# A change to a kernel

A Trainium2 kernel in raw Bass. Each change is traced through the code before it is run; then its result is given, and at the end why.

## The inputs

The reference program's inputs, by name, type and shape:

~~~text
x: float32 [8, 128, 256]
ctx_2048: float32 [8, 128, 256]
g_xattn: float32 [2]
g_ffn: float32 [2]
L0_xattn_ssm_kernel: float32 [16, 256]
L0_xattn_D: float32 [16]
L0_ffn_base_W: float32 [256, 256]
L0_ffn_router_W: float32 [32, 256]
L0_ffn_A: float32 [64, 256]
L0_ffn_B: float32 [256, 64]
L0_ffn_biases: float32 [64]
L1_xattn_wq: float32 [256, 256]
L1_xattn_bq: float32 [256]
L1_xattn_wkv: float32 [512, 256]
L1_xattn_bkv: float32 [512]
L1_xattn_wp: float32 [256, 256]
L1_xattn_bp: float32 [256]
L1_ffn_gate: float32 [8, 256]
L1_ffn_expert_bias: float32 [8]
L1_ffn_w1: float32 [8, 128, 256]
L1_ffn_w2: float32 [8, 256, 128]
L1_ffn_w3: float32 [8, 128, 256]
L1_ffn_shared_w1: float32 [128, 256]
L1_ffn_shared_w2: float32 [256, 128]
L1_ffn_shared_w3: float32 [128, 256]
~~~

## The kernel

This version passes the check below. Parts that the changes do not touch are left out, as marked.

~~~python
from contextlib import ExitStack
import concourse.bass as bass
from concourse import mybir
F32 = mybir.dt.float32
BF16 = mybir.dt.bfloat16
ALU = mybir.AluOpType
ACT = mybir.ActivationFunctionType
AX = mybir.AxisListType
P = 128
VW = 32
NB = 8
DM = 256
NH0, HD0 = 16, 8
NL = DM // P
NH1, HD1 = 16, 16
NR, RP, TOPK = 64, 2, 8
NE, HID = 8, 128
GT = 4
NG = NB // GT
EPS = 1e-5
QMAX = 127.0
SMIN = 1e-8
LORA = TOPK * 16.0 / TOPK
ROUND = 1.5 * 2.0 ** 23
GONE = -3.0e38
FULL = 3.0e38
NS = 14
D_AT, BIAS_AT = 0, NH0
BV_AT = BIAS_AT + NR
BP_AT = BV_AT + DM
EB_AT = BP_AT + DM
G_AT = EB_AT + NE
ROWS = G_AT + 4
class Steps:
    def __init__(self, eng, sem):
        self.eng, self.sem, self.n = eng, sem, 0
    def mark(self, ins):
        ins.then_inc(self.sem, 1)
        self.n += 1
    def wait(self):
        self.eng.wait_ge(self.sem, self.n)
def build(nc, x, ctxr, kpad, consts, rows, cols, wff, bt, wkv, wqp, gate, w1, w3, w2, sw1, sw3, sw2, out):
    with ExitStack() as ctx:
        def sb(name, shape, dt=F32):
            return ctx.enter_context(nc.sbuf_tensor(name, shape, dt))
        def sem(name):
            return ctx.enter_context(nc.semaphore(name))
        PS = ctx.enter_context(nc.psum_tensor("PS", [P, 8, 512], F32))
        X = sb("X", [P, NB, DM])
# ... lines 50 to 54 left out
        CON = sb("CON", [P, 2 * P + 8])
        ROW = sb("ROW", [P, ROWS])
# ... lines 57 to 61 left out
        IDB = sb("IDB", [P, P], BF16)
        TG = sb("TG", [P, 4])
        MV = sb("MV", [P, NB, 2])
        ST6 = sb("ST6", [P, NB, 6])
        RS = sb("RS", [P, NB])
# ... lines 67 to 71 left out
        SWPB = sb("SWPB", [P, DM])
        BPG = sb("BPG", [P, DM])
        ONES = sb("ONES", [P, P])
        SM = sb("SM", [P, 512])
        I = CON[:, 0:P]
# ... lines 77 to 80 left out
        def carve(region, at=0):
            at = [at]
            def take(n, dt=F32):
                a = at[0]
                words = n if dt is F32 else n // 2
                at[0] += words
                v = region[:, a:a + words]
                return v if dt is F32 else v.bitcast(dt)
# ... lines 89 to 112 left out
        GW = t(NL * NE).rearrange("p (k n) -> p k n", k=NL)
        HST = t(512)
        XPB = t(NB * DM).rearrange("p (b d) -> p b d", b=NB)
# ... lines 116 to 128 left out
        AZ = t(2 * DM).rearrange("p (a d) -> p a d", a=2)
        AT_ = t(2 * DM).rearrange("p (a d) -> p a d", a=2)
# ... lines 131 to 134 left out
        O = t(2 * DM).rearrange("p (a d) -> p a d", a=2)
        OT_ = t(2 * DM).rearrange("p (a d) -> p a d", a=2)
        OQ = t(2 * DM, BF16).rearrange("p (a d) -> p a d", a=2)
        OQT = t(2 * DM, BF16).rearrange("p (a k n) -> p a k n", a=2, k=NL)
# ... lines 139 to 144 stand in the diff
        t = carve(R2, R2A)
# ... lines 146 to 166 stand in the diff
        gates = sem("gates")
        rstd0 = sem("rstd0")
        z0 = sem("z0")
# ... lines 170 to 183 left out
        ktr, kev = sem("ktr"), sem("kev")
        vtr, vev = sem("vtr"), sem("vev")
        isum = sem("isum")
        x1 = sem("x1")
        f_ln, f_rs, f_z = sem("f_ln"), sem("f_rs"), sem("f_z")
        f_tr, f_zt, f_mm = sem("f_tr"), sem("f_zt"), sem("f_mm")
        f_ex, f_rt, f_mt, f_me, f_lo, x2 = (sem("f_ex"), sem("f_rt"), sem("f_mt"), sem("f_me"), sem("f_lo"),
                                            sem("x2"))
        ones_s = sem("ones_s")
        v_ones = sem("v_ones")
        xpb = sem("xpb")
        a_ln, a_rs, a_z, a_zq = sem("a_ln"), sem("a_rs"), sem("a_z"), sem("a_zq")
        a_tr, a_zt, a_mm, a_q0, a_qt, a_q = (sem("a_tr"), sem("a_zt"), sem("a_mm"), sem("a_q0"), sem("a_qt"),
                                             sem("a_q"))
        a_s, a_mx, a_sub, a_et, a_ex, a_pv = (sem("a_s"), sem("a_mx"), sem("a_sub"), sem("a_et"), sem("a_ex"),
                                              sem("a_pv"))
        o_pe, o_nt = sem("o_pe"), sem("o_nt")
        o_n, o_q, o_tr, o_ev, o_mm, o_y, x3 = (sem("o_n"), sem("o_q"), sem("o_tr"), sem("o_ev"), sem("o_mm"),
# ... lines 202 to 214 stand in the diff
        def dve_sums(n):
            return n % 4 == 3
        def products(eng, a, h):
# ... lines 218 to 224 left out
        def _(sp):
            sp.dma_start(CT[:, :, :, :], ctxr).then_inc(L["ctx"], 16)
            for n in range(len(TC) - 1):
                lo, hi = TC[n], TC[n + 1]
                src = bass.AP(kpad.tensor, lo * 384, [[1, P], [384, hi - lo], [1, 2 * P]])
                sp.dma_start(T[:, lo:hi, :], src).then_inc(L["k%d" % n], 16)
            sp.dma_start(WKV[:, :, :], wkv).then_inc(L["wkv"], 16)
# ... lines 232 to 242 left out
        def _(pool):
# ... lines 244 to 267 left out
            for name, dst, src in (("w1", W1, w1), ("w3", W3, w3), ("w2", W2, w2)):
                pool.dma_start(dst, src).then_inc(L[name], 16)
            pool.wait_ge(prep, PREP)
            def block_keys(b):
                if b == 0:
                    pool.wait_ge(kev, 2)
                if b == GT:
                    pool.wait_ge(kev, 2 * NG)
                if b >= 2:
                    pool.wait_ge(a_s, 2 * (b - 1))
                for c in range(2):
                    nc.gpsimd.tensor_tensor(KBD[:, b % 2, 8 * c:8 * c + 8, :],
                                            KT[:, c, b, :].unsqueeze(1).to_broadcast([P, 8, P]),
                                            MASK.unsqueeze(2).to_broadcast([P, 8, P]), ALU.mult).then_inc(kbd, 1)
# ... lines 282 to 302 stand in the diff
            act.dma_start(CON[:, :], consts).then_inc(L["con"], 16)
            act.dma_start(ROW[:, :], rows.to_broadcast([P, ROWS])).then_inc(L["row"], 16)
            act.dma_start(COL[:, :], cols).then_inc(L["col"], 16)
            act.dma_start(WQP[:, :, :], wqp).then_inc(L["wqp"], 16)
            act.wait_ge(L["row"], 16)
            nc.scalar.activation(TG[:, :], ROW[:, G_AT:G_AT + 4], ACT.Tanh).then_inc(gates, 1)
            nc.scalar.preload_act_table_set("natural_log_exp_and_others")
            act.wait_ge(ones_s, 2)
            def rstd(sem_in, count, lo, hi, done, base):
                act.wait_ge(sem_in, count)
                nc.scalar.activation(LNV[:, lo:hi], MV[:, lo:hi, 1:2].rearrange("p a b -> p (a b)"), ACT.Ln,
                                     bias=EPSC[:, 0:1]).then_inc(done, 1)
                act.wait_ge(done, base + 1)
                nc.scalar.activation(RS[:, lo:hi], LNV[:, lo:hi], ACT.Exp, scale=-0.5).then_inc(done, 1)
# ... lines 317 to 327 left out
            def keys_out(u):
                g, c = divmod(u, 2)
                act.wait_ge(ktr, u + 1)
                nc.scalar.activation(KT[:, c, GT * g:GT * g + GT, :],
                                     PS[:, 4, :].rearrange("p (b m) -> p b m", b=GT),
                                     ACT.Identity, bias=COL[:, 2 + c:3 + c]).then_inc(kev, 1)
            def f_rstd(b):
                rstd(f_ln, 2 * (b + 1), b, b + 1, f_rs, 2 * b)
            def f_evac(b):
                act.wait_ge(f_tr, b + 1)
                nc.scalar.copy(FZT[:, b % 2, :, :],
                               PS[:, 2 + b % 2, 0:DM].rearrange("p (k n) -> p k n", k=NL)
                               ).then_inc(f_zt, 1)
            def f_exp(b):
                act.wait_ge(f_mm, b + 1)
                nc.scalar.activation(FE[:, b % 2, :], PS[:, 6 + b % 2, 0:32], ACT.Exp, scale=-1.0
                                     ).then_inc(f_ex, 1)
            def f_mev(b):
# ... lines 346 to 362 stand in the diff
                act.wait_ge(a_z, 5 * (b + 1))
                nc.scalar.activation(AQ[:, b % 2, :], AT_[:, b % 2, :], ACT.Copy, bias=-ROUND).then_inc(a_zq, 1)
            def a_zt_(b):
                act.wait_ge(a_tr, b + 1)
                nc.scalar.copy(AQT[:, b % 2, :, :],
                               PS[:, 6, 0:P].bitcast(BF16).rearrange("p (k n) -> p k n", k=NL)).then_inc(a_zt, 1)
            def a_q0_(b):
                act.wait_ge(a_mm, b + 1)
                nc.scalar.activation(Q0[:, b % 2, :], PS[:, 6, P:P + DM], ACT.Copy, scale=AS[:, b:b + 1]
                                     ).then_inc(a_q0, 1)
            def a_q_(b):
                act.wait_ge(a_qt, b + 1)
                for c in range(2):
                    nc.scalar.activation(AQH[:, b % 2, c, :], PS[:, 6, P * c:P * c + P], ACT.Identity,
                                         bias=COL[:, c:c + 1], scale=WS[:, c:c + 1]).then_inc(a_q, 1)
            def a_exp(b, k):
                act.wait_ge(a_et, 4 * b + k + 1)
                nc.scalar.activation(ET[:, b % 2, 4 * k:4 * k + 4, :],
                                     PS[:, 4 + k % 2, :].rearrange("p (h n) -> p h n", h=4), ACT.Exp
                                     ).then_inc(a_ex, 1)
            def o_pe_(b):
                act.wait_ge(a_pv, b + 1)
                nc.scalar.copy(OTS[:, b % 2, :], PS[:, 7, :]).then_inc(o_pe, 1)
# ... lines 386 to 450 stand in the diff
            st = Steps(dve, ln0)
            st_z = Steps(dve, z0)
            def toeplitz(h):
                if h in TC:
                    dve.wait_ge(L["k%d" % TC.index(h)], 16)
                V_.scalar_tensor_tensor(T[:, h, 0:P], J, ROW[:, D_AT + h:D_AT + h + 1], T[:, h, 0:P],
                                        ALU.mult, ALU.add).then_inc(toep, 1)
# ... lines 458 to 537 left out
            def values_out(b):
                if b == 0:
                    dve.wait_ge(v_ones, 2)
                dve.wait_ge(vtr, b + 1)
                V_.tensor_tensor(V[:, b, :, 0:16], PS[:, 5, 0:DM].rearrange("p (h d) -> p h d", h=NH1),
                                 ROW[:, BV_AT:BV_AT + DM].rearrange("p (h d) -> p h d", h=NH1), ALU.add
                                 ).then_inc(vev, 1)
            def stats(b, s):
                s.mark(V_.bn_stats(ST6[:, b, :], X[:, b, :]))
                s.wait()
                s.mark(V_.bn_aggr(MV[:, b, :], ST6[:, b, :]))
            s_ln, s_rt, s_z = Steps(dve, f_ln), Steps(dve, f_rt), Steps(dve, f_z)
            def f_x1(b):
                dve.wait_ge(isum, b + 1)
                V_.tensor_tensor(X[:, b, :], X[:, b, :], PS[:, b % 2, 0:DM], ALU.add).then_inc(x1, 1)
                dve.wait_ge(x1, b + 1)
                stats(b, s_ln)
            def f_z_(b):
                dve.wait_ge(f_rs, 2 * (b + 1))
                if b >= 2:
                    dve.wait_ge(f_tr, b - 1)
                s_z.mark(V_.tensor_scalar(FZ[:, b % 2, :], X[:, b, :], MV[:, b, 0:1], RS[:, b:b + 1],
                                          ALU.subtract, ALU.mult))
            def f_route(b):
# ... lines 562 to 570 left out
                s.wait()
                s.mark(V_.max(FM8[:, a, :], FL[:, a, :]))
                s.wait()
                s.mark(V_.match_replace(FR[:, a, :], FM8[:, a, :], FL[:, a, :], GONE))
                s.wait()
                s.mark(V_.scalar_tensor_tensor(FSP[:, a, :], FR[:, a, :], GONE, FL[:, a, :], ALU.is_equal, ALU.mult,
                                               accum_out=FSUM[:, a:a + 1]))
                s.wait()
                s.mark(V_.reciprocal(FRS[:, a:a + 1], FSUM[:, a:a + 1]))
                s.wait()
                s.mark(V_.scalar_tensor_tensor(FMG[:, a, :], PS[:, 6 + a, 32:96], FRS[:, a:a + 1],
                                               FSP[:, a, :], ALU.mult, ALU.mult))
            def f_out(b):
# ... lines 584 to 618 stand in the diff
                V_.tensor_reduce(MX1[:, b % 2, 8 * c:8 * c + 8], S4[:, 8 * c:8 * c + 8, :], AX.X, ALU.max
                                 ).then_inc(a_mx, 1)
            def a_subtract(b, c):
                a, ks = b % 2, slice(8 * c, 8 * c + 8)
                dve.wait_ge(a_mx, 2 * b + c + 1)
                if b >= 2:
# ... lines 625 to 718 stand in the diff
                        b = GT * g + j
                        V_.scalar_tensor_tensor(X[:, b, :], PS[:, j // 2, DM * (j % 2):DM * (j % 2) + DM],
                                                TG[:, 3:4], X[:, b, :], ALU.mult, ALU.add).then_inc(x4, 1)
        @block.tensor
        def _(pe):
            M = nc.tensor.matmul
            TR = nc.tensor.transpose
# ... lines 726 to 771 left out
            for w in range(2):
                for k in range(NL):
                    for c in range(2):
                        at = ((w * NL + k) * 2 + c) * 64
# ... lines 776 to 810 left out
            def f_lora(b):
                pe.wait_ge(f_me, b + 1)
                M(PS[:, 6 + b % 2, 96:352], FMT[0:NR, b % 2, :], BT[:, :], start=False, stop=True,
                  skip_group_check=True).then_inc(f_lo, 1)
            pe.wait_ge(L["wff"], 16)
            pe.wait_ge(L["bt"], 16)
            for s in range(NB + 2):
# ... lines 818 to 824 left out
                if s < 2 * NG:
                    keys(s)
                if 1 <= s <= NB:
# ... lines 828 to 839 stand in the diff
            def a_project(b):
                pe.wait_ge(a_zt, b + 1)
                for k in range(NL):
                    ins = M(PS[:, 6, P:P + DM], AQT[:, b % 2, k, :], WQI[:, 0, k, :], start=(k == 0),
                            stop=(k == NL - 1))
                ins.then_inc(a_mm, 1)
            def a_q_transpose(b):
                pe.wait_ge(a_q0, b + 1)
                for c in range(2):
                    ins = TR(PS[:, 6, P * c:P * c + P], Q0[:, b % 2, P * c:P * c + P], I)
                ins.then_inc(a_qt, 1)
            def a_scores(b, c):
                if c == 0:
                    pe.wait_ge(a_q, 2 * (b + 1))
# ... lines 854 to 859 stand in the diff
                            start=True, stop=True)
# ... lines 861 to 866 stand in the diff
                    ins = TR(PS[:, 4 + k % 2, P * h:P * h + P], SS[:, b % 2, 4 * k + h, :], I)
                ins.then_inc(a_et, 1)
# ... lines 869 to 874 stand in the diff
                            ET[:, b % 2, 4 * k + n, :], start=True, stop=True)
                if k == 3:
                    ins.then_inc(a_pv, 1)
            def o_rows(b):
                pe.wait_ge(o_pe, b + 1)
                for k in range(4):
                    ins = TR(PS[:, 7, P * k:P * k + P], OTS[:, b % 2, P * k:P * k + P], I)
# ... lines 882 to 888 stand in the diff
                ins.then_inc(o_tr, 1)
            def o_project(b):
                pe.wait_ge(o_ev, b + 1)
                for k in range(NL):
# ... lines 893 to 965 stand in the diff
                        pe.wait_ge((e_si, e_ht)[n], v - 1)
                    for k in range(NL):
                        lhs = w[:, k, e, :] if e < NE else s[:, k, :]
                        rhs = XBT[:, u % 2, k, :] if e < NE else MZT[:, g, k, :]
                        ins = M(PS[:, 2 + 2 * n + v % 2, :], lhs, rhs, start=(k == 0), stop=(k == NL - 1))
                    ins.then_inc(e_h, 1)
            def e_out(v):
                g, e = divmod(v, NE + 1)
                pe.wait_ge(e_ht, v + 1)
                if e == 0 and g >= 1:
                    pe.wait_ge(x4, GT * g)
                for j in range(GT):
                    src = HT[:, v % 2, :] if e < NE else HST
                    ins = M(PS[:, j // 2, DM * (j % 2):DM * (j % 2) + DM], src[:, P * j:P * j + P],
# ... lines 980 to 998 stand in the diff
    import concourse.bacc as bacc
    from concourse.bass_utils import run_bass_kernel_spmd
# ... lines 1001 to 1037 left out
~~~

## The check

Each version is built for the chip and then run in the instruction-level simulator with its race detector on. The run must end, and the outputs must be finite and agree with the reference within bounds. A version can fail by a data race, a semaphore race, a deadlock, NaN or inf, wrong values, a read of memory that it has not written, or a refusal by the build. The simulator fills memory that was never written with NaN and refuses most reads of bytes that still belong to an earlier tile. The race detector takes semaphore waits and drains, with what follows from them, as order. Queue order serves between TensorE's matmuls and transposes, except in the row-tile case below; on another engine it does not order a compute instruction's write after an earlier compute instruction's read, whatever the distance. It also counts as data races, when nothing orders them, two engines on one PSUM bank and 32-partition quadrant, reads included; two matmuls from different row tiles of one tiling mode into one bank and quadrant; and two Pool instructions in which different Q7 cores both read or both write the same 16 partitions, the cores being counted from each operand's start partition. A wait on an engine's compute instruction covers its earlier compute instructions. Most reads of SBUF or PSUM bytes last written under another tensor's name are refused, padding included.

## Change 1, to the kernel above

~~~diff
--- before.py
+++ after.py
@@ -139,6 +139,8 @@
         SS = t(2 * 16 * P).rearrange("p (a k m) -> p a k m", a=2, k=16)
         ET = t(2 * 16 * P).rearrange("p (a k n) -> p a k n", a=2, k=16)
         t = carve(T_R)
+        XB = t(2 * GT * DM, BF16).rearrange("p (a b d) -> p a b d", a=2, b=GT)
+        XBT = t(2 * NL * 512, BF16).rearrange("p (a k n) -> p a k n", a=2, k=NL)
         Q0 = t(2 * DM).rearrange("p (a d) -> p a d", a=2)
         Y = t(2 * DM).rearrange("p (a d) -> p a d", a=2)
         OTS = t(2 * 512).rearrange("p (a n) -> p a n", a=2)
@@ -146,21 +148,16 @@
         MX = QT[:, :, :, :].rearrange("p a b n -> p (a b n)").rearrange("p (b d) -> p b d", b=NB)
         t2 = carve(CT[:, :, :, :].rearrange("p a b n -> p (a b n)"))
         MZT = t2(NG * NL * 512).rearrange("p (g k n) -> p g k n", g=NG, k=NL)
-        XB = t(2 * GT * DM, BF16).rearrange("p (a b d) -> p a b d", a=2, b=GT)
-        XBT = t(2 * NL * 512, BF16).rearrange("p (a k n) -> p a k n", a=2, k=NL)
         HS = t(2 * 512).rearrange("p (a n) -> p a n", a=2)
         HT = t(2 * 512, BF16).rearrange("p (a n) -> p a n", a=2)
         AM, AS, AR = SM[:, 0:8], SM[:, 8:16], SM[:, 16:24]
         OM, OS, OR = SM[:, 24:32], SM[:, 32:40], SM[:, 40:48]
         MX1 = SM[:, 48:48 + 32].rearrange("p (a k) -> p a k", a=2)
         RO = SM[:, 80:80 + 32].rearrange("p (a k) -> p a k", a=2)
-        GE = SM[:, 112:112 + 16].rearrange("p (a n) -> p a n", a=2)
-        GE1 = SM[:, 128:128 + 16].rearrange("p (a n) -> p a n", a=2)
-        GS = SM[:, 144:144 + 16].rearrange("p (a n) -> p a n", a=2)
-        GM = SM[:, 160:160 + 16].rearrange("p (a n) -> p a n", a=2)
-        GR = SM[:, 176:176 + 2 * NS].rearrange("p (a n) -> p a n", a=2)
-        GL = SM[:, 208:208 + 2 * NS].rearrange("p (a n) -> p a n", a=2)
-        GG = SM[:, 240:240 + 64].rearrange("p (b n) -> p b n", b=NB)
+        take = carve(SM, 112)
+        GE, GE1, GS, GM = (take(GT * NE).rearrange("p (b n) -> p b n", b=GT) for _ in range(4))
+        GR, GL = (take(GT * NS).rearrange("p (b n) -> p b n", b=GT) for _ in range(2))
+        GG = take(NB * NE).rearrange("p (b n) -> p b n", b=NB)
         L = {n: sem("ld_" + n) for n in ("x", "ctx", "k0", "k1", "k2", "k3", "con", "row", "col", "wff", "bt", "wkv", "wqp",
                                          "gate", "w1", "w3", "w2", "sw1", "sw3", "sw2")}
         ln0 = sem("ln0")
@@ -202,13 +199,14 @@
                                                sem("o_y"), sem("x3"))
         m_ln, m_rs, m_z, m_tr, m_zt, m_gl, m_ge, m_gt = (sem("m_ln"), sem("m_rs"), sem("m_z"), sem("m_tr"),
                                                          sem("m_zt"), sem("m_gl"), sem("m_ge"), sem("m_gt"))
-        e_xb, e_tr, e_ta, e_td, e_h, e_si, e_ht, e_acc = (sem("e_xb"), sem("e_tr"), sem("e_ta"), sem("e_td"),
-                                                          sem("e_h"), sem("e_si"), sem("e_ht"), sem("e_acc"))
+        e_xb, e_tr, e_td, e_h, e_si, e_ht, e_acc = (sem("e_xb"), sem("e_tr"), sem("e_td"), sem("e_h"),
+                                                    sem("e_si"), sem("e_ht"), sem("e_acc"))
+        o_sc = sem("o_sc")
         v_dg = sem("v_dg")
         x4, stored = sem("x4"), sem("stored")
         PREP = 15
         FRT = 8
-        MGT = 6
+        MGT = 2 * GT + 4
         block = ctx.enter_context(nc.Block())
         def pool_has(h):
             return h % 2 == 1 and h < 13
@@ -282,21 +280,36 @@
             def bias_rows(b):
                 pool.wait_ge(x2, b + 1)
                 nc.gpsimd.tensor_tensor(XPB[:, b, :], X[:, b, :], BPG[:, :], ALU.add).then_inc(xpb, 1)
+            def finish(b):
+                pool.wait_ge(o_y, b + 1)
+                nc.gpsimd.tensor_tensor(Y[:, b % 2, :], Y[:, b % 2, :], SWPB[:, :], ALU.mult).then_inc(o_sc, 1)
+                pool.wait_ge(o_sc, b + 1)
+                nc.gpsimd.tensor_tensor(X[:, b, :], Y[:, b % 2, :], XPB[:, b, :], ALU.add).then_inc(x3, 1)
+            def expert_rows(u):
+                g, e = divmod(u, NE)
+                pool.wait_ge(m_gt, MGT * (g + 1))
+                if u >= 2:
+                    pool.wait_ge(e_tr, u - 1)
+                for j in range(GT):
+                    b = GT * g + j
+                    nc.gpsimd.tensor_scalar(XB[:, u % 2, j, :], MX[:, b, :], GG[:, b, e:e + 1], 1.0,
+                                            ALU.mult, ALU.mult).then_inc(e_xb, 1)
             pool.wait_ge(isum, NB)
             for b in range(NB):
                 block_keys(b)
                 bias_rows(b)
-            for g in range(NG):
-                pool.wait_ge(m_gt, MGT * GT * (g + 1))
-                pool.wait_ge(m_z, GT * (g + 1))
-                for e in range(NE):
-                    u = NE * g + e
-                    if u >= 2:
-                        pool.wait_ge(e_tr, u - 1)
-                    for j in range(GT):
-                        b = GT * g + j
-                        nc.gpsimd.tensor_scalar(XB[:, u % 2, j, :], MX[:, b, :], GG[:, b, e:e + 1], 1.0,
-                                                ALU.mult, ALU.mult).then_inc(e_xb, 1)
+                if b == 0:
+                    pool.wait_ge(v_dg, 3)
+                if b >= 4:
+                    finish(b - 4)
+            finish(NB - 4)
+            finish(NB - 3)
+            expert_rows(0)
+            finish(NB - 2)
+            expert_rows(1)
+            finish(NB - 1)
+            for u in range(2, NG * NE):
+                expert_rows(u)
         @block.scalar
         def _(act):
             act.dma_start(X[:, :, :], x).then_inc(L["x"], 16)
@@ -346,17 +359,6 @@
                 act.wait_ge(f_mt, b + 1)
                 nc.scalar.activation(FMT[0:NR, b % 2, :], PS[0:NR, 2 + b % 2, 0:P], ACT.Copy, scale=LORA
                                      ).then_inc(f_me, 1)
-            for s in range(NB + 2):
-                if 1 <= s <= NB:
-                    f_evac(s - 1)
-                if s >= 2:
-                    f_mev(s - 2)
-                if s < NB:
-                    f_rstd(s)
-                if 1 <= s <= NB:
-                    f_exp(s - 1)
-                if s < 2 * NG:
-                    keys_out(s)
             def a_rstd(b):
                 rstd(a_ln, 2 * (b + 1), b, b + 1, a_rs, 2 * b)
             def a_zq_(b):
@@ -386,65 +388,97 @@
             def o_q_(b):
                 act.wait_ge(o_n, 6 * (b + 1))
                 nc.scalar.activation(OQ[:, b % 2, :], OT_[:, b % 2, :], ACT.Copy, bias=-ROUND).then_inc(o_q, 1)
+            def o_y_(b):
+                act.wait_ge(o_mm, b + 1)
+                if b >= 2:
+                    act.wait_ge(x3, b - 1)
+                nc.scalar.activation(Y[:, b % 2, :], PS[:, 6, P:P + DM], ACT.Copy, scale=OS[:, b:b + 1]
+                                     ).then_inc(o_y, 1)
             def o_ev_(b):
                 act.wait_ge(o_tr, b + 1)
                 nc.scalar.copy(OQT[:, b % 2, :, :],
                                PS[:, 6, 0:P].bitcast(BF16).rearrange("p (k n) -> p k n", k=NL)
                                ).then_inc(o_ev, 1)
-            a_rstd(0)
-            a_zq_(0)
+            def m_rstd(b):
+                rstd(m_ln, 2 * (b + 1), b, b + 1, m_rs, 2 * b)
+            def m_zt_(b):
+                act.wait_ge(m_tr, b + 1)
+                nc.scalar.copy(MZT[:, b // GT, :, P * (b % GT):P * (b % GT) + P],
+                               PS[:, 6, 0:DM].rearrange("p (k n) -> p k n", k=NL)).then_inc(m_zt, 1)
+            def m_ge_(g):
+                act.wait_ge(m_gl, g + 1)
+                if g >= 1:
+                    act.wait_ge(m_gt, MGT * g)
+                nc.scalar.activation(GE[:, :, :], PS[:, 6, 0:GT * NE].rearrange("p (b n) -> p b n", b=GT), ACT.Exp,
+                                     scale=-1.0).then_inc(m_ge, 1)
+            for s in range(NB + 2):
+                if 1 <= s <= NB:
+                    f_evac(s - 1)
+                if s >= 2:
+                    f_mev(s - 2)
+                if s < NB:
+                    f_rstd(s)
+                if 1 <= s <= NB:
+                    f_exp(s - 1)
+                if s < 2 * NG:
+                    keys_out(s)
+                if s == NB:
+                    a_rstd(0)
+                    a_zq_(0)
+            a_rstd(1)
             a_zt_(0)
+            a_zq_(1)
             a_q0_(0)
+            a_rstd(2)
             a_q_(0)
-            a_rstd(1)
-            a_zq_(1)
+            a_zt_(1)
+            a_q0_(1)
+            a_q_(1)
+            a_zq_(2)
             for s in range(NB + 2):
+                if s + 2 < NB:
+                    a_zt_(s + 2)
+                if s >= 4:
+                    m_rstd(s - 4)
+                if 1 <= s <= NB:
+                    a_exp(s - 1, 0)
+                if s + 2 < NB:
+                    a_q0_(s + 2)
+                if 1 <= s <= NB:
+                    a_exp(s - 1, 1)
+                if s + 2 < NB:
+                    a_q_(s + 2)
+                if s + 3 < NB:
+                    a_rstd(s + 3)
+                if 1 <= s <= NB:
+                    a_exp(s - 1, 2)
                 if s >= 2:
+                    o_q_(s - 2)
                     o_ev_(s - 2)
                 if 1 <= s <= NB:
-                    a_exp(s - 1, 0)
-                    a_exp(s - 1, 1)
-                if s + 1 < NB:
-                    a_zt_(s + 1)
-                if 1 <= s <= NB:
-                    a_exp(s - 1, 2)
-                if s + 1 < NB:
-                    a_q0_(s + 1)
-                if 1 <= s <= NB:
                     a_exp(s - 1, 3)
-                if s + 1 < NB:
-                    a_q_(s + 1)
+                if s >= 2:
+                    o_y_(s - 2)
                 if 1 <= s <= NB:
                     o_pe_(s - 1)
-                if s + 2 < NB:
-                    a_rstd(s + 2)
-                    a_zq_(s + 2)
-                if 1 <= s <= NB:
-                    o_q_(s - 1)
-            for b in range(NB + 1):
-                if b < NB:
-                    rstd(m_ln, 2 * (b + 1), b, b + 1, m_rs, 2 * b)
-                    act.wait_ge(m_tr, b + 1)
-                    nc.scalar.copy(MZT[:, b // GT, :, P * (b % GT):P * (b % GT) + P],
-                                   PS[:, 4 + b % 2, 0:DM].rearrange("p (k n) -> p k n", k=NL)
-                                   ).then_inc(m_zt, 1)
-                if b >= 1:
-                    act.wait_ge(m_gl, b)
-                    nc.scalar.activation(GE[:, (b - 1) % 2, :], PS[:, 6 + (b - 1) % 2, 0:NE], ACT.Exp, scale=-1.0
-                                         ).then_inc(m_ge, 1)
-            def half_evac(u):
-                act.wait_ge(e_tr, u + 1)
-                nc.scalar.copy(XBT[:, u % 2, 0, :], PS[:, 6, 0:256].bitcast(BF16)).then_inc(e_ta, 1)
-            half_evac(0)
+                if s + 3 < NB:
+                    a_zq_(s + 3)
+                if s >= 4:
+                    m_zt_(s - 4)
+                if s == NB - 1:
+                    m_ge_(0)
+            m_rstd(NB - 2)
+            m_zt_(NB - 2)
             for v in range(UNITS):
-                g, e = divmod(v, NE + 1)
-                u = NE * g + e
-                if e < NE and u + 1 < NG * NE:
-                    half_evac(u + 1)
                 act.wait_ge(e_h, 2 * v + 1)
                 if v >= 2:
                     act.wait_ge(e_ht, v - 1)
                 nc.scalar.activation(HS[:, v % 2, :], PS[:, 2 + v % 2, :], ACT.Silu).then_inc(e_si, 1)
+                if v == 2:
+                    m_rstd(NB - 1)
+                    m_zt_(NB - 1)
+                if v == 4:
+                    m_ge_(1)
         @block.vector
         def _(dve):
             V_ = nc.vector
@@ -584,35 +618,31 @@
                 dve.wait_ge(f_lo, b + 1)
                 V_.scalar_tensor_tensor(X[:, b, :], PS[:, 6 + b % 2, 96:352], TG[:, 2:3], X[:, b, :], ALU.mult,
                                         ALU.add).then_inc(x2, 1)
-            for s in range(NB + 2):
-                if s < NB:
-                    f_x1(s)
-                if s >= 2:
-                    f_out(s - 2)
-                if s < NB:
-                    f_z_(s)
-                if s < NB:
-                    values_out(s)
-                if 1 <= s <= NB:
-                    f_route(s - 1)
-            s_al, s_az, s_on, s_y = Steps(dve, a_ln), Steps(dve, a_z), Steps(dve, o_n), Steps(dve, o_y)
-            def a_stats(b):
-                dve.wait_ge(x2, b + 1)
-                stats(b, s_al)
-            def a_quant(b):
+            s_al, s_az, s_on = Steps(dve, a_ln), Steps(dve, a_z), Steps(dve, o_n)
+            def a_stats(b, k):
+                if k == 0:
+                    dve.wait_ge(x2, b + 1)
+                    s_al.mark(V_.bn_stats(ST6[:, b, :], X[:, b, :]))
+                else:
+                    s_al.wait()
+                    s_al.mark(V_.bn_aggr(MV[:, b, :], ST6[:, b, :]))
+            def a_quant(b, k):
                 a, s = b % 2, s_az
-                dve.wait_ge(a_rs, 2 * (b + 1))
-                if b >= 2:
-                    dve.wait_ge(a_zq, b - 1)
-                s.mark(V_.tensor_scalar(AZ[:, a, :], X[:, b, :], MV[:, b, 0:1], RS[:, b:b + 1], ALU.subtract, ALU.mult))
-                s.wait()
-                s.mark(V_.tensor_reduce(AM[:, b:b + 1], AZ[:, a, :], AX.X, ALU.max, apply_absolute_value=True))
-                s.wait()
-                s.mark(V_.tensor_scalar(AS[:, b:b + 1], AM[:, b:b + 1], 1.0 / QMAX, SMIN, ALU.mult, ALU.max))
-                s.wait()
-                s.mark(V_.reciprocal(AR[:, b:b + 1], AS[:, b:b + 1]))
-                s.wait()
-                s.mark(V_.tensor_scalar(AT_[:, a, :], AZ[:, a, :], AR[:, b:b + 1], ROUND, ALU.mult, ALU.add))
+                s.wait()
+                if k == 0:
+                    dve.wait_ge(a_rs, 2 * (b + 1))
+                    s.mark(V_.tensor_scalar(AZ[:, a, :], X[:, b, :], MV[:, b, 0:1], RS[:, b:b + 1],
+                                            ALU.subtract, ALU.mult))
+                elif k == 1:
+                    s.mark(V_.tensor_reduce(AM[:, b:b + 1], AZ[:, a, :], AX.X, ALU.max, apply_absolute_value=True))
+                elif k == 2:
+                    s.mark(V_.tensor_scalar(AS[:, b:b + 1], AM[:, b:b + 1], 1.0 / QMAX, SMIN, ALU.mult, ALU.max))
+                elif k == 3:
+                    s.mark(V_.reciprocal(AR[:, b:b + 1], AS[:, b:b + 1]))
+                else:
+                    if b >= 2:
+                        dve.wait_ge(a_zq, b - 1)
+                    s.mark(V_.tensor_scalar(AT_[:, a, :], AZ[:, a, :], AR[:, b:b + 1], ROUND, ALU.mult, ALU.add))
             S4 = PS[:, 0:4, :].rearrange("p g (k m) -> p (g k) m", k=4)
             def a_max(b, c):
                 dve.wait_ge(a_s, 2 * b + c + 1)
@@ -625,94 +655,148 @@
                     dve.wait_ge(a_et, 4 * (b - 2) + 2 * c + 2)
                 V_.tensor_tensor(SS[:, a, ks, :], S4[:, ks, :], MX1[:, a, ks].unsqueeze(2).to_broadcast([P, 8, P]),
                                  ALU.subtract).then_inc(a_sub, 1)
-            def o_norm(b):
+            def o_norm(b, k):
                 a, s = b % 2, s_on
                 o = PS[:, 7, :].rearrange("p (h d) -> p h d", h=NH1)
-                dve.wait_ge(o_nt, b + 1)
-                s.mark(V_.reciprocal(RO[:, a, :], o[:, :, 16:17].rearrange("p h d -> p (h d)")))
-                s.wait()
-                if b >= 2:
-                    dve.wait_ge(o_q, b - 1)
-                s.mark(V_.tensor_tensor(O[:, a, :].rearrange("p (h d) -> p h d", h=NH1), o[:, :, 0:16],
-                                        RO[:, a, :].unsqueeze(2).to_broadcast([P, NH1, HD1]), ALU.mult))
-                s.wait()
-                s.mark(V_.tensor_reduce(OM[:, b:b + 1], O[:, a, :], AX.X, ALU.max, apply_absolute_value=True))
-                s.wait()
-                s.mark(V_.tensor_scalar(OS[:, b:b + 1], OM[:, b:b + 1], 1.0 / QMAX, SMIN, ALU.mult, ALU.max))
-                s.wait()
-                s.mark(V_.reciprocal(OR[:, b:b + 1], OS[:, b:b + 1]))
-                s.wait()
-                s.mark(V_.tensor_scalar(OT_[:, a, :], O[:, a, :], OR[:, b:b + 1], ROUND, ALU.mult, ALU.add))
-            def o_fin(b):
-                a = b % 2
-                dve.wait_ge(o_mm, b + 1)
-                s_y.mark(V_.scalar_tensor_tensor(Y[:, a, :], PS[:, 6, P:P + DM], OS[:, b:b + 1], SWPB[:, :], ALU.mult,
-                                                 ALU.mult))
-                s_y.wait()
-                dve.wait_ge(xpb, b + 1)
-                V_.tensor_tensor(X[:, b, :], Y[:, a, :], XPB[:, b, :], ALU.add).then_inc(x3, 1)
-            dve.wait_ge(v_dg, 3)
-            for b in range(2):
-                a_stats(b)
-                a_quant(b)
-            for s in range(NB + 2):
-                if s < NB:
-                    a_max(s, 0)
-                if s >= 2:
-                    o_fin(s - 2)
-                if s < NB:
-                    a_subtract(s, 0)
-                    a_max(s, 1)
-                    if s + 2 < NB:
-                        a_stats(s + 2)
-                    a_subtract(s, 1)
-                if s + 2 < NB:
-                    a_quant(s + 2)
-                if 1 <= s <= NB:
-                    o_norm(s - 1)
+                s.wait()
+                if k == 0:
+                    dve.wait_ge(o_nt, b + 1)
+                    s.mark(V_.reciprocal(RO[:, a, :], o[:, :, 16:17].rearrange("p h d -> p (h d)")))
+                elif k == 1:
+                    s.mark(V_.tensor_tensor(O[:, a, :].rearrange("p (h d) -> p h d", h=NH1), o[:, :, 0:16],
+                                            RO[:, a, :].unsqueeze(2).to_broadcast([P, NH1, HD1]), ALU.mult))
+                elif k == 2:
+                    s.mark(V_.tensor_reduce(OM[:, b:b + 1], O[:, a, :], AX.X, ALU.max, apply_absolute_value=True))
+                elif k == 3:
+                    s.mark(V_.tensor_scalar(OS[:, b:b + 1], OM[:, b:b + 1], 1.0 / QMAX, SMIN, ALU.mult, ALU.max))
+                elif k == 4:
+                    s.mark(V_.reciprocal(OR[:, b:b + 1], OS[:, b:b + 1]))
+                else:
+                    if b >= 2:
+                        dve.wait_ge(o_q, b - 1)
+                    s.mark(V_.tensor_scalar(OT_[:, a, :], O[:, a, :], OR[:, b:b + 1], ROUND, ALU.mult, ALU.add))
             s_ml, s_mg = Steps(dve, m_ln), Steps(dve, m_gt)
+            def m_stats(b, k):
+                if k == 0:
+                    dve.wait_ge(x3, b + 1)
+                    s_ml.mark(V_.bn_stats(ST6[:, b, :], X[:, b, :]))
+                else:
+                    s_ml.wait()
+                    s_ml.mark(V_.bn_aggr(MV[:, b, :], ST6[:, b, :]))
             def m_rows(b):
-                dve.wait_ge(x3, b + 1)
-                stats(b, s_ml)
                 dve.wait_ge(m_rs, 2 * (b + 1))
                 V_.tensor_scalar(MX[:, b, :], X[:, b, :], MV[:, b, 0:1], RS[:, b:b + 1], ALU.subtract, ALU.mult
                                  ).then_inc(m_z, 1)
-            def m_gates(b):
-                a, s = b % 2, s_mg
-                dve.wait_ge(m_ge, b + 1)
-                s.mark(V_.tensor_scalar(GE1[:, a, :], GE[:, a, :], 1.0, None, ALU.add))
-                s.wait()
-                s.mark(V_.reciprocal(GS[:, a, :], GE1[:, a, :]))
-                s.wait()
-                s.mark(V_.tensor_tensor(GL[:, a, 0:NE], GS[:, a, :], ROW[:, EB_AT:EB_AT + NE], ALU.add))
-                s.wait()
-                s.mark(V_.max(GM[:, a, :], GL[:, a, :]))
-                s.wait()
-                s.mark(V_.match_replace(GR[:, a, :], GM[:, a, :], GL[:, a, :], GONE))
-                s.wait()
-                s.mark(V_.scalar_tensor_tensor(GG[:, b, :], GR[:, a, 0:NE], GONE, GS[:, a, :], ALU.is_equal,
-                                               ALU.mult))
-            dve.wait_ge(ones_s, 3)
-            for b in range(NB + 1):
-                if b < NB:
-                    m_rows(b)
-                if b >= 1:
-                    m_gates(b - 1)
-            def half_evac(u):
+            def m_gates(g):
+                s = s_mg
+                dve.wait_ge(m_ge, g + 1)
+                s.mark(V_.tensor_scalar(GE1[:, :, :], GE[:, :, :], 1.0, None, ALU.add))
+                s.wait()
+                s.mark(V_.reciprocal(GS[:, :, :], GE1[:, :, :]))
+                s.wait()
+                s.mark(V_.tensor_tensor(GL[:, :, 0:NE], GS[:, :, :],
+                                        ROW[:, EB_AT:EB_AT + NE].unsqueeze(1).to_broadcast([P, GT, NE]), ALU.add))
+                s.wait()
+                for j in range(GT):
+                    s.mark(V_.max(GM[:, j, :], GL[:, j, :]))
+                s.wait()
+                for j in range(GT):
+                    s.mark(V_.match_replace(GR[:, j, :], GM[:, j, :], GL[:, j, :], GONE))
+                s.wait()
+                s.mark(V_.scalar_tensor_tensor(GG[:, GT * g:GT * g + GT, :], GR[:, :, 0:NE], GONE, GS[:, :, :],
+                                               ALU.is_equal, ALU.mult))
+            for s in range(NB + 2):
+                if s < NB:
+                    f_x1(s)
+                if s >= 2:
+                    f_out(s - 2)
+                if s < NB:
+                    f_z_(s)
+                if s < NB:
+                    values_out(s)
+                if 1 <= s <= NB:
+                    f_route(s - 1)
+                if s == NB - 1:
+                    a_stats(0, 0)
+                    a_stats(0, 1)
+                    a_stats(1, 0)
+                    a_stats(1, 1)
+                if s == NB:
+                    for k in range(5):
+                        a_quant(0, k)
+            a_stats(2, 0)
+            a_quant(1, 0)
+            a_stats(2, 1)
+            for k in range(1, 5):
+                a_quant(1, k)
+            for k in range(5):
+                a_quant(2, k)
+            for s in range(NB + 2):
+                now, norm, new, moe = s < NB, s >= 2, s + 3 < NB, 3 <= s <= NB + 1
+                if norm:
+                    o_norm(s - 2, 0)
+                if new:
+                    a_stats(s + 3, 0)
+                if norm:
+                    o_norm(s - 2, 1)
+                if new:
+                    a_stats(s + 3, 1)
+                if now:
+                    a_max(s, 0)
+                if norm:
+                    o_norm(s - 2, 2)
+                if now:
+                    a_subtract(s, 0)
+                if norm:
+                    o_norm(s - 2, 3)
+                if s >= 4:
+                    m_rows(s - 4)
+                if norm:
+                    o_norm(s - 2, 4)
+                if now:
+                    a_max(s, 1)
+                if norm:
+                    o_norm(s - 2, 5)
+                if now:
+                    a_subtract(s, 1)
+                if new:
+                    a_quant(s + 3, 0)
+                if moe:
+                    m_stats(s - 3, 0)
+                if new:
+                    a_quant(s + 3, 1)
+                if moe:
+                    m_stats(s - 3, 1)
+                if new:
+                    for k in range(2, 5):
+                        a_quant(s + 3, k)
+                if s == NB:
+                    dve.wait_ge(ones_s, 3)
+                    m_gates(0)
+            m_rows(NB - 2)
+            def turned(u):
                 dve.wait_ge(e_tr, u + 1)
-                V_.tensor_copy(XBT[:, u % 2, 1, :], PS[:, 7, 0:256].bitcast(BF16)).then_inc(e_td, 1)
-            half_evac(0)
+                V_.tensor_copy(XBT[:, u % 2, :, :], PS[:, 7, :].bitcast(BF16).rearrange("p (k n) -> p k n", k=NL)
+                               ).then_inc(e_td, 1)
+            turned(0)
             for v in range(UNITS):
                 g, e = divmod(v, NE + 1)
                 u = NE * g + e
                 if e < NE and u + 1 < NG * NE:
-                    half_evac(u + 1)
+                    turned(u + 1)
                 dve.wait_ge(e_h, 2 * v + 2)
                 dve.wait_ge(e_si, v + 1)
                 if v >= 2:
                     dve.wait_ge(e_acc, v - 1)
                 dst = HT[:, v % 2, :] if e < NE else HST
                 V_.tensor_tensor(dst, HS[:, v % 2, :], PS[:, 4 + v % 2, :], ALU.mult).then_inc(e_ht, 1)
+                if v == 1:
+                    m_stats(NB - 1, 0)
+                    m_stats(NB - 1, 1)
+                if v == 2:
+                    m_rows(NB - 1)
+                if v == 4:
+                    m_gates(1)
                 if e == NE:
                     dve.wait_ge(e_acc, v + 1)
                     for j in range(GT):
@@ -828,12 +912,20 @@
                     f_dense(s - 1)
                 if s >= 2:
                     f_lora(s - 2)
+            def chain_free(s):
+                if s == NB:
+                    pe.wait_ge(m_ge, 1)
+                elif s >= 5:
+                    pe.wait_ge(m_zt, s - 4)
+                elif s >= 3:
+                    pe.wait_ge(o_y, s - 2)
+                elif s >= -1:
+                    pe.wait_ge(a_q, 2 * (s + 2))
+                else:
+                    pe.wait_ge(x2, NB - 1)
             def a_transpose(b):
                 pe.wait_ge(a_zq, b + 1)
-                if b >= 3:
-                    pe.wait_ge(o_y, b - 2)
-                if b >= 1:
-                    pe.wait_ge(a_q, 2 * b)
+                chain_free(b - 2)
                 for k in range(NL):
                     ins = TR(PS[:, 6, 64 * k:64 * k + 64].bitcast(BF16), AQ[:, b % 2, P * k:P * k + P], IDB[:, :])
                 ins.then_inc(a_tr, 1)
@@ -854,6 +946,10 @@
                 pe.wait_ge(kbd, 2 * b + c + 1)
                 if b >= 1:
                     pe.wait_ge(a_sub, 2 * (b - 1) + c + 1)
+                elif c == 0:
+                    pe.wait_ge(x1, NB)
+                else:
+                    pe.wait_ge(f_me, NB)
                 for n in range(2):
                     ins = M(PS[:, 2 * c + n, :], AQH[:, b % 2, c, :],
                             KBD[:, b % 2, 8 * c + 4 * n:8 * c + 4 * n + 4, :].rearrange("p k m -> p (k m)"),
@@ -861,6 +957,8 @@
                 ins.then_inc(a_s, 1)
             def a_turn(b, k):
                 pe.wait_ge(a_sub, 2 * b + k // 2 + 1)
+                if b == 0:
+                    pe.wait_ge((kev, vev)[k % 2], (2 * NG, NB)[k % 2])
                 if 4 * b + k >= 2:
                     pe.wait_ge(a_ex, 4 * b + k - 1)
                 for h in range(4):
@@ -869,6 +967,8 @@
             def a_values(b, k):
                 if b >= 1 and k == 0:
                     pe.wait_ge(o_n, 6 * (b - 1) + 2)
+                elif k == 0:
+                    pe.wait_ge(x2, NB)
                 pe.wait_ge(a_ex, 4 * b + k + 1)
                 for n in range(4):
                     ins = M(PS[VW * n:VW * n + VW, 7, P * k:P * k + P], V[:, b, 4 * k + n, :],
@@ -882,7 +982,10 @@
                 ins.then_inc(o_nt, 1)
             def o_transpose(b):
                 pe.wait_ge(o_q, b + 1)
-                pe.wait_ge(a_q, 2 * min(b + 2, NB))
+                if b + 4 < NB:
+                    pe.wait_ge(a_q, 2 * (b + 5))
+                else:
+                    chain_free(b + 2)
                 for k in range(NL):
                     at = 64 * k
                     ins = TR(PS[:, 6, at:at + 64].bitcast(BF16), OQ[:, b % 2, P * k:P * k + P], IDB[:, :])
@@ -893,73 +996,82 @@
                     ins = M(PS[:, 6, P:P + DM], OQT[:, b % 2, k, :], WQI[:, 1, k, :], start=(k == 0),
                             stop=(k == NL - 1))
                 ins.then_inc(o_mm, 1)
-            pe.wait_ge(x2, NB)
             a_transpose(0)
             a_project(0)
             a_q_transpose(0)
-            for s in range(NB + 2):
-                if s < NB:
-                    a_scores(s, 0)
+            a_scores(0, 0)
+            a_transpose(1)
+            a_project(1)
+            a_scores(0, 1)
+            a_q_transpose(1)
+            def m_transpose(b):
+                pe.wait_ge(m_z, b + 1)
+                if b < NB - 2:
+                    pe.wait_ge(o_y, b + 3)
+                else:
+                    pe.wait_ge(o_y, NB)
+                    pe.wait_ge(m_zt, b)
+                for k in range(NL):
+                    ins = TR(PS[:, 6, P * k:P * k + P], MX[:, b, P * k:P * k + P], I)
+                ins.then_inc(m_tr, 1)
+            def m_logits(g):
+                if g == 0:
+                    pe.wait_ge(L["gate"], 16)
+                pe.wait_ge(m_zt, GT * (g + 1))
+                for j in range(GT):
+                    for k in range(NL):
+                        ins = M(PS[:, 6, NE * j:NE * j + NE], MZT[:, g, k, P * j:P * j + P], GW[:, k, :],
+                                start=(k == 0), stop=(k == NL - 1))
+                ins.then_inc(m_gl, 1)
+            for s in range(NB + 1):
+                if s + 2 < NB:
+                    a_transpose(s + 2)
+                if s >= 1:
+                    a_turn(s - 1, 0)
+                if s + 2 < NB:
+                    a_project(s + 2)
+                if s >= 1:
+                    a_turn(s - 1, 1)
+                    a_values(s - 1, 0)
+                if s + 2 < NB:
+                    a_q_transpose(s + 2)
+                if s + 1 < NB:
+                    a_scores(s + 1, 0)
+                if s >= 1:
+                    a_turn(s - 1, 2)
+                    a_values(s - 1, 1)
                 if s >= 2:
                     o_transpose(s - 2)
-                if 1 <= s <= NB:
-                    a_turn(s - 1, 0)
+                if s >= 1:
+                    a_turn(s - 1, 3)
+                    a_values(s - 1, 2)
                 if s >= 2:
                     o_project(s - 2)
-                if 1 <= s <= NB:
-                    a_turn(s - 1, 1)
-                    a_values(s - 1, 0)
-                if s < NB:
-                    a_scores(s, 1)
+                if s >= 1:
+                    a_values(s - 1, 3)
                 if s + 1 < NB:
-                    a_transpose(s + 1)
-                if 1 <= s <= NB:
-                    a_turn(s - 1, 2)
-                    a_values(s - 1, 1)
-                if s + 1 < NB:
-                    a_project(s + 1)
-                if 1 <= s <= NB:
-                    a_turn(s - 1, 3)
-                    a_values(s - 1, 2)
-                if s + 1 < NB:
-                    a_q_transpose(s + 1)
-                if 1 <= s <= NB:
-                    a_values(s - 1, 3)
+                    a_scores(s + 1, 1)
+                if s >= 1:
                     o_rows(s - 1)
-            pe.wait_ge(x3, NB)
-            pe.wait_ge(L["gate"], 16)
-            for b in range(NB + 1):
-                if b < NB:
-                    pe.wait_ge(m_z, b + 1)
-                    if b >= 2:
-                        pe.wait_ge(m_zt, b - 1)
-                    for k in range(NL):
-                        ins = TR(PS[:, 4 + b % 2, P * k:P * k + P], MX[:, b, P * k:P * k + P], I)
-                    ins.then_inc(m_tr, 1)
-                if b >= 1:
-                    c = b - 1
-                    pe.wait_ge(m_zt, c + 1)
-                    if c >= 2:
-                        pe.wait_ge(m_ge, c - 1)
-                    for k in range(NL):
-                        ins = M(PS[:, 6 + c % 2, 0:NE], MZT[:, c // GT, k, P * (c % GT):P * (c % GT) + P],
-                                GW[:, k, :], start=(k == 0), stop=(k == NL - 1))
-                    ins.then_inc(m_gl, 1)
+                if s >= 4:
+                    m_transpose(s - 4)
+                if s == NB - 1:
+                    m_logits(0)
             def e_turn(u):
                 pe.wait_ge(e_xb, GT * (u + 1))
+                if u >= 1:
+                    pe.wait_ge(e_td, u)
+                else:
+                    pe.wait_ge(o_n, 6 * (NB - 1) + 2)
                 for k in range(NL):
-                    if u >= 1:
-                        pe.wait_ge((e_ta, e_td)[k], u)
                     for j in range(GT):
-                        at = 64 * j
-                        ins = TR(PS[:, 6 + k, at:at + 64].bitcast(BF16), XB[:, u % 2, j, P * k:P * k + P],
-                                 IDB[:, :])
+                        at = 256 * k + 64 * j
+                        ins = TR(PS[:, 7, at:at + 64].bitcast(BF16), XB[:, u % 2, j, P * k:P * k + P], IDB[:, :])
                 ins.then_inc(e_tr, 1)
             def e_hidden(v):
                 g, e = divmod(v, NE + 1)
                 u = NE * g + e
                 if e < NE:
-                    pe.wait_ge(e_ta, u + 1)
                     pe.wait_ge(e_td, u + 1)
                 for n, (w, s) in enumerate(((W1, SW1), (W3, SW3))):
                     if v >= 2:
@@ -980,19 +1092,30 @@
                             W2[:, e, :] if e < NE else SW2, start=(e == 0 and j % 2 == 0),
                             stop=(e == NE), skip_group_check=True)
                 ins.then_inc(e_acc, 1)
-            pe.wait_ge(m_ge, NB)
             for name in ("w1", "w3", "w2", "sw1", "sw3", "sw2"):
                 pe.wait_ge(L[name], 16)
+            pe.wait_ge(a_sub, 2 * NB)
+            pe.wait_ge(a_ex, 4 * NB)
             e_turn(0)
+            o_transpose(NB - 1)
             for v in range(UNITS + 1):
                 g, e = divmod(v, NE + 1)
                 u = NE * g + e
                 if v < UNITS:
-                    if e < NE and u + 1 < NG * NE:
+                    if v >= 1 and e < NE and u + 1 < NG * NE:
                         e_turn(u + 1)
                     e_hidden(v)
                 if v >= 1:
                     e_out(v - 1)
+                if v == 0:
+                    o_project(NB - 1)
+                    m_transpose(NB - 3)
+                    m_transpose(NB - 2)
+                    e_turn(1)
+                if v == 2:
+                    m_transpose(NB - 1)
+                if v == 3:
+                    m_logits(1)
 _OUT = ((8, 128, 256), "float32")
 def kernel(**inputs):
     import numpy as np
~~~

### Trace

1. The hunks in diff order.
- Views: XB and XBT move from the R2 carve to the T_R carve ahead of Q0, Y, OTS; HS and HT move down in R2; GE, GE1, GS, GM, GR, GL become GT-wide in SM; GG moves.
- Semaphores: `e_ta` goes, `o_sc` comes, `MGT` becomes `2 * GT + 4`.
- Pool: `finish(b)` (Y scaling, X write) and `expert_rows(u)`, interleaved with keys and bias rows.
- ACT: `o_y_`, `m_rstd`, `m_zt_`, `m_ge_` join the attention loop; tail work sits after it and inside the expert loop.
- DVE: stats, quant and norm are split into steps; `m_stats`, `m_rows`, `m_gates` interleave; `half_evac` becomes `turned` on bank 7.
- PE: `chain_free` guards bank 6; the attention loop runs `range(NB + 1)`; `o_transpose(7)`, `o_project(7)` and `m_transpose(5..7)` move next to the expert loop.

2. Space and counts. T_R now takes 1024 (XB) + 1024 (XBT) + 512 (Q0) + 512 (Y) + 1024 (OTS) = 4096 words. T is indexed by 16 heads of 256 words, also 4096, though the T_R line is left out. SM: 112 + 4·32 = 240, + 2·56 = 352, + 64 = 416, under 512. `m_gates` marks 1+1+1+4+4+1 = 12, and MGT is 12. These agree.

3. Does `finish` read XPB without a wait on `xpb`? `bias_rows(b)` precedes `finish(b)` on Pool, and `pool.wait_ge(o_sc, b + 1)` waits on a later Pool instruction, which covers the earlier ones. The same wait orders the X write after the X read in `bias_rows`. ACT's next write of `Y[:, b % 2]` has `act.wait_ge(x3, b - 1)`. Closed. All `finish` operands are SBUF, so Pool's lack of PSUM access, which the Trainium skill's PSUM page states, is respected; the PSUM read is on ACT in `o_y_`.

4. Entry of attention. `a_transpose(0)` uses `chain_free(-2)`, which is `x2 >= 7`. Bank 6 held the even FFN blocks, the last being 6, so `f_out(6)` has read it. `a_scores(0,0)` writes banks 0 and 1 after `x1 >= 8`; `a_scores(0,1)` writes banks 2 and 3 after `f_me >= 8`. `a_turn(0,0)` waits `kev >= 4` for bank 4, `a_turn(0,1)` waits `vev >= 8` for bank 5, and `a_values(0,0)` waits `x2 >= 8` for bank 7. Each bank has its guard.

5. Bank 6 through the loop, PE side.
- s=2: `o_transpose(0)` waits `a_q >= 10`, block 4's chain.
- s=3: `a_transpose(5)` waits `o_y >= 1`.
- s=4: `m_transpose(0)` waits `o_y >= 3`, after `o_project(2)`.
- s=5: `a_transpose(7)` waits `m_zt >= 1`.
- s=7: `m_transpose(3)` waits `o_y >= 6`, then `m_logits(0)` waits `m_zt >= 4`.
- s=8: `o_transpose(6)` waits `m_ge >= 1`; `m_transpose(4)` waits `o_y >= 7`.

Each wait names the reader of the previous occupant. No bank conflict here.

6. Same-engine reuse. `a_quant(b, k)` and `o_norm(b, k)` begin with `s.wait()`, so a rewrite of AZ or O follows its last DVE read. AT_ has `a_zq >= b - 1`, OT_ has `o_q >= b - 1`. `AQH` slot s%2 is rewritten by `a_q_(s+2)` after `a_qt >= s+3`; that PE instruction follows `a_scores(s, 1)`, so the wait covers its read. `GE` of group 1 waits `m_gt >= 12`. Closed.

7. Progress in the middle, s=4. ACT `m_rstd(0)` needs `m_ln >= 2`, from DVE `m_stats(0)` at s=3, which needs `x3 >= 1`. Pool reaches `finish(0)` after `block_keys(4)`, needing `a_s >= 6`; `a_scores(2,1)` is in PE s=1. DVE `a_quant(7,0)` needs `a_rs >= 16`; ACT issues `a_rstd(7)` after `a_q_(6)`, which PE feeds early in s=4. No cycle.

8. Progress at the end of the loops, s=8. PE runs `o_project(6)`, `o_rows(7)`, `m_transpose(4)`. ACT runs `o_y_(6)`, `o_pe_(7)`, `m_zt_(4)`. DVE runs `m_stats(5)` on `x3 >= 6` and then `m_gates(0)` on `m_ge >= 1`. Pool's `expert_rows(0)` gets `m_gt >= 12`. PE then reaches `e_turn(0)`, with `e_xb >= 4` and `o_n >= 44`; DVE provides the latter by `o_norm(7, 1)` at s=9. `o_transpose(7)` follows with `o_q >= 8` and `m_zt >= 5`. All are reachable.

9. The next PE instructions. The expert loop at v=0 skips `e_turn`, runs `e_hidden(0)`, and only then reaches
`if v == 0: o_project(NB - 1)`.
`e_hidden(0)` has e=0, u=0, hence `pe.wait_ge(e_td, u + 1)`, that is `e_td >= 1`. Who gives it? Only `turned(0)` on DVE.

10. DVE's path to `turned(0)`. At s=9 it does `o_norm(7, ...)`, `m_rows(5)` on `m_rs >= 12`, and `m_stats(6)` on `x3 >= 7`; Pool's `finish(6)` supplies that after `expert_rows(0)`. After the loop stands `m_rows(NB - 2)`, ahead of `turned(0)`. It holds `dve.wait_ge(m_rs, 2 * (b + 1))` with b=6: `m_rs >= 14`.

11. ACT's path to `m_rs = 14`. In the loop `m_rstd(s - 4)` stops at b=5 (s=9), leaving `m_rs` at 12. `m_rstd(NB - 2)` stands after the loop. ACT's s=9 pass runs `m_rstd(5)`, `o_q_(7)`, `o_ev_(7)`, then `o_y_(s - 2)` = `o_y_(7)`, whose first line is `act.wait_ge(o_mm, b + 1)`: `o_mm >= 8`. The ACT wait blocks everything later in that stream, `m_rstd(6)` included.

12. Who raises `o_mm` to 8? Each `o_project` increments once. The PE loop `range(NB + 1)` calls it for s=2..8, blocks 0 to 6, giving 7. The eighth is the call in step 9, after `e_hidden(0)`. The circle is:
- PE waits `e_td >= 1` before `o_project(7)`;
- DVE waits `m_rs >= 14` before `turned(0)`;
- ACT waits `o_mm >= 8` before `m_rstd(6)`.

Could another path break it? `e_td` has no other increment, `m_rs` counts two per `rstd` call, and `o_mm` counts one per project. Each engine has its own in-order instruction stream, as the Trainium skill's architecture page describes. `m_zt_(5)`, also ahead of `m_rstd(6)`, waits `m_tr >= 6`, likewise produced only after `o_project(7)`. The circle is closed on every schedule.

13. Remaining places. Pool would go on to `expert_rows(1)`, then stop in `finish(7)` on `o_y >= 8`, downstream of the same stall. The v_dg, AZ and HS placements depend on left-out lines and give no fault in the printed ones.

14. Ranking. Banks, slots and counts before the expert loop hold in the printed code. The three-engine circle at `e_hidden(0)`, `m_rows(6)` and `o_y_(7)` is certain and independent of timing. The forecast is a hang at the seam between attention and the experts.

Verdict before the run: it deadlocks (chance of passing: 3 in 100).

### Result

The version deadlocked.

~~~text
DeadlockException: Deadlock detected!
simulate(): machine quiescent with 22 timeline(s) still parked — deadlock:
  core 0 I-1713: parked on SemWait { wait: SyncWait { sync_type: semaphore, id: 187, ant_name: Some("m_rs"), wait_mode: sem_ge_imm, wait_value: Some(14), wait_reg: None }, receive_overhead_ns: 7 }
  core 0 I-2809: parked on SemWait { wait: SyncWait { sync_type: semaphore, id: 196, ant_name: Some("e_td"), wait_mode: sem_ge_imm, wait_value: Some(1), wait_reg: None }, receive_overhead_ns: 29 }
  core 0 I-326: parked on SemWait { wait: SyncWait { sync_type: semaphore, id: 184, ant_name: Some("o_y"), wait_mode: sem_ge_imm, wait_value: Some(8), wait_reg: None }, receive_overhead_ns: 35 }
[cut]
~~~

## Trying a fix

Step 12 found it: `m_rs` 14 is DVE in `m_rows(6)`, `e_td` 1 is PE in `e_hidden(0)`, `o_y` 8 is Pool in `finish(7)`. Only `turned(0)` must move ahead; hoisting `o_project(7)` alone would leave ACT at `m_zt_(5)`.

~~~diff
--- before.py
+++ after.py
@@ -774,5 +774,4 @@
                     dve.wait_ge(ones_s, 3)
                     m_gates(0)
-            m_rows(NB - 2)
             def turned(u):
                 dve.wait_ge(e_tr, u + 1)
@@ -780,4 +779,5 @@
                                ).then_inc(e_td, 1)
             turned(0)
+            m_rows(NB - 2)
             for v in range(UNITS):
                 g, e = divmod(v, NE + 1)
~~~

`turned(0)` needs only `e_tr` 1, from `e_turn(0)`. Then `e_hidden(0)`, `o_project(7)` and `m_transpose(5)` run, so ACT reaches `m_rstd(6)`. `m_rows(6)` still precedes `turned(1)`, as `m_transpose(6)` precedes `e_turn(1)`. The later waits for block 7 and group 1 recount without a circle. What remains is the placement of HS and HT beside a late XPB read, and it rests on left-out lines. A pass is likely. Chance of passing: 85 in 100.

The patched version passed the check.

The pass, in the simulator and not on a chip, confirms that the patch cures the fault with one reordering and no added wait. It gives up only the place of `m_rows(6)` ahead of `turned(0)`. "Only `turned(0)` must move ahead" is too strong: hoisting `o_project(7)` with `m_transpose(5)`, or `m_rstd(6)` before `o_y_(7)`, also opens the circle. The forecast's doubt about HS and XPB rested on left-out lines; no fault showed.

## Why change 1 failed

An engine stopped at a wait cannot reach the later instructions of its own stream, so a set of engines hangs when each waits for an increment that stands behind another's wait. The rule comes from the code and the separate streams of the Trainium skill's architecture page. Before the change, `o_project(7)` ran in PE's attention loop, and the router rows ended before PE's first expert instruction. A chip would hang as well: no other increment can meet these waits.

The trace in hindsight. Steps 9 to 12 decided it, and they hold when recounted. Step 13's stop of Pool in `finish(7)` on `o_y >= 8` is also in the message. The bank guards of step 5 recount correctly, and the patched version keeps those lines. Step 2's size of T and step 13's remark on AZ and HS rested on left-out lines; the pass of the patched version leaves no checker fault there.

To carry over. When the last blocks of one phase are moved among the first units of the next, list for each engine the order of its waits at the seam, and follow each wait to the instruction that raises it and what stands before that instruction on its own queue.
